# A change to a kernel

A Trainium2 kernel in raw Bass. Each change is traced through the code before it is run; then its result is given, and at the end why.

## The inputs

From the reference program:

~~~python
kernel_name = 'mk_adj_resnorm_d2_adj_r2_572d19'
_drawn_inputs = setup_inputs
def setup_inputs(seed: int=0):
    np.random.seed(seed)
    _w = jnp.asarray
    def _rec_inputs():
        import jax
        import jax.numpy as jnp
        _gk = jax.random.key(seed)
        x = -0.0002928 + 1 * jax.random.normal(jax.random.fold_in(_gk, 1), (8192, 128), jnp.float32)
        _a = jax.random.bernoulli(jax.random.fold_in(_gk, 2), 0.00195312, (8192, 8192))
        _a = jnp.logical_or(_a, jnp.swapaxes(_a, -1, -2))
        _a = jnp.logical_or(_a, jnp.eye(8192, dtype=bool))
        adj = _a.astype(jnp.int32)
        return (x, adj)
    x, adj = _rec_inputs()
    def _L0_gnn_setup():
        import jax, jax.numpy as jnp
        import numpy as np
        N = 8192
        F_IN = 128
        F_OUT = 128
        key = jax.random.key(seed)
        k1, k2, k3 = jax.random.split(key, 3)
        x = jax.random.normal(k1, (N, F_IN), dtype=jnp.float32)
        adj = jax.random.randint(k2, (N, N), 0, 2, dtype=jnp.int32)
        stdv = np.sqrt(6.0 / (2 * F_IN + F_OUT)).astype(np.float32)
        weight = jax.random.uniform(k3, (2 * F_IN, F_OUT), dtype=jnp.float32, minval=-stdv, maxval=stdv)
        bias = jnp.zeros((F_OUT,), dtype=jnp.float32)
        return {'x': x, 'adj': adj, 'weight': weight, 'bias': bias}
    _L0_gnn_all = _L0_gnn_setup()
    _L0_gnn_in = {k: v for k, v in _L0_gnn_all.items() if k in ('weight', 'bias')}
    del _L0_gnn_all
    def _L1_gnn_setup():
        import jax, jax.numpy as jnp
        import numpy as np
        N, IN_DIM, OUT_DIM = (4096, 128, 128)
        key = jax.random.key(seed)
        k1, k2, k3, k4 = jax.random.split(key, 4)
        x = jax.random.normal(k1, (N, IN_DIM), dtype=jnp.float32)
        adj = jax.random.randint(k2, (N, N), 0, 2, dtype=jnp.int32)
        W = jax.random.normal(k3, (OUT_DIM, IN_DIM), dtype=jnp.float32) / np.sqrt(IN_DIM)
        a = jax.random.normal(k4, (2 * OUT_DIM,), dtype=jnp.float32) / np.sqrt(2 * OUT_DIM)
        return {'x': x, 'adj': adj, 'W': W, 'a': a}
    _L1_gnn_all = _L1_gnn_setup()
    _L1_gnn_in = {k: v for k, v in _L1_gnn_all.items() if k in ('W', 'a')}
    del _L1_gnn_all
    return {'x': x, 'adj': adj, 'L0_gnn_weight': _L0_gnn_in['weight'], 'L0_gnn_bias': _L0_gnn_in['bias'], 'L1_gnn_W': _L1_gnn_in['W'], 'L1_gnn_a': _L1_gnn_in['a']}
def setup_inputs(seed=0):
    import zlib
    import numpy as np
    out = dict(_drawn_inputs(seed))
    spreads = {'L0_gnn_bias': (0.0, 0.1)}
    factors = {}
    for name, (base, spread) in spreads.items():
        noise = np.random.default_rng([zlib.crc32(name.encode()), seed]).standard_normal(out[name].shape)
        drawn = base * np.exp(spread * noise) if base else spread * noise
        out[name] = jnp.asarray(drawn.astype(out[name].dtype))
    for name, factor in factors.items():
        out[name] = (out[name] * factor).astype(out[name].dtype)
    return out
~~~

## The kernel

This version passes the check below. Parts that the changes do not touch are left out, as marked.

~~~python
import math
from contextlib import ExitStack
import concourse.bass as bass
from concourse import mybir
def bass_two_graph_layers(
    nc: bass.Bass,
    x: bass.AP,
    adj: bass.AP,
    w0: bass.AP,
    b0: bass.AP,
    w1: bass.AP,
    a1: bass.AP,
    out: bass.AP,
):
    fp32, fp16, fp8 = mybir.dt.float32, mybir.dt.float16, mybir.dt.float8e4
    i32, u32 = mybir.dt.int32, mybir.dt.uint32
    ALU, ACT, AX = mybir.AluOpType, mybir.ActivationFunctionType, mybir.AxisListType
    N, F = x.shape
    P = 128
    QUAD = 32
    NQ = P // QUAD
    BYTES = 4
    JQ = N // NQ
    NB = JQ // (QUAD * BYTES)
    NBLK = NB * BYTES
    TILES = N // P
    GROUP = 4
    GROUPS = TILES // GROUP
    TW = NB * P
    SLOTS = 3
    CHECKS = 2
    QUARTERS = 4
    QBLK = NBLK // QUARTERS
    HCOLS = F + 1
    XCOLS = 2 * F + 2
    LO = F + 1
    COUNT = F
    FIRST_INLINE = 3
    EARLY = FIRST_INLINE * GROUP
    def bands_of(g):
        return g - 1 if g >= FIRST_INLINE else 0
    XSCALE = 4096.0
    X_MAX, X_MIN = 15.0, 2.0 ** -14
    W_SHIFT = 8.0 * math.log(2.0)
    E_ABOVE = 3.0 * math.log(2.0)
    W_CAP = W_SHIFT + E_ABOVE + 0.01
    E_BELOW = 7.0
    W_NORM2 = 7.0
    EPS = 1e-5
    EDGE = [0x38, 0x38, 0x38, 0x40]
    BIT = [0x08, 0x10, 0x20, 0x40]
    BIT_SCALE = [2.0 ** -6, 2.0 ** -5, 2.0 ** -3, 1.0]
    def every_byte(b):
        return b * 0x01010101
    turns = [(GROUP * 0 + c) for c in range(GROUP)]
    for g in range(1, GROUPS // 2):
        for c in range(GROUP):
            turns += [GROUP * g + c, GROUP * (GROUPS - g) + c]
    turns += [GROUP * (GROUPS // 2) + c for c in range(GROUP)]
    loads = []
    for t in turns:
        if t // GROUP not in loads:
            loads.append(t // GROUP)
    turns_alone = [t for t in turns if bands_of(t // GROUP) == 0]
    turn_of = {t: u for u, t in enumerate(turns)}
    VERDICT = 8
    order_of = {g: j for j, g in enumerate(loads)}
    def last_turn(j):
        return turn_of[GROUP * loads[j] + GROUP - 1]
    packed_dram = nc.dram_tensor("packed_adj", (GROUPS, P, TW), u32, kind="Internal").ap()
    part_dram = nc.dram_tensor("partial_sums", (GROUPS, P, GROUP * HCOLS), fp32, kind="Internal").ap()
    h_dram = nc.dram_tensor("g_h_rows", (N, HCOLS), fp32, kind="Internal").ap()
    x1_dram = nc.dram_tensor("g_x1_rows", (N, F), fp32, kind="Internal").ap()
    e_dram = nc.dram_tensor("g_e_row", (TILES, P), fp32, kind="Internal").ap()
    adj_rows = adj.rearrange("(r g q c) (a j) -> g c a q r j", r=NQ, q=QUAD, c=BYTES, a=NQ)
    x_quarters = x.rearrange("(a s b w c) f -> s a w b (c f)", a=NQ, s=QUARTERS, b=NB // QUARTERS, w=QUAD, c=BYTES)
    out_groups = out.rearrange("(a g w c) f -> g a w c f", a=NQ, w=QUAD, c=BYTES)
    adj_tiles = adj.rearrange("(t p) j -> t p j", p=P)
    x_tiles = x.rearrange("(t p) f -> t p f", p=P)
    h_tiles = h_dram.rearrange("(t p) f -> t p f", p=P)
    x1_tiles = x1_dram.rearrange("(t p) f -> t p f", p=P)
    e_tiles = e_dram.rearrange("t (p o) -> t p o", o=1)
    e_row = e_dram.rearrange("(o t) p -> o (t p)", o=1)
    out_tiles = out.rearrange("(t p) f -> t p f", p=P)
    ctx = ExitStack()
    with ctx:
        def sb(name, shape, dt):
            return ctx.enter_context(nc.sbuf_tensor(name, shape, dt))
        def ps(name):
            return ctx.enter_context(nc.psum_tensor(name, [P, 512], fp32))
        def sem(name):
            return ctx.enter_context(nc.semaphore(name))
        adj_in = sb("adj_in", [P, SLOTS, 2, JQ], i32)
        edges = sb("edges", [P, 2, 2, JQ], fp8)
        edgesT = sb("edgesT", [P, 2, TW], u32)
        packed = sb("packed", [P, 2, TW], u32)
        parts0 = sb("parts0", [P, NBLK, XCOLS], fp16)
        parts1 = sb("parts1", [P, NBLK, XCOLS], fp16)
        x_all = sb("x_all", [P, NBLK, F], fp32)
        partial = sb("partial", [P, 2, GROUP, HCOLS], fp32)
        h_row = sb("h_row", [P, 2, GROUP, HCOLS], fp32)
        stray = sb("stray", [P, TW // CHECKS], u32)
        xb = sb("xb", [P, 4, F], fp32)
        agg_lo = sb("agg_lo", [P, HCOLS], fp32)
        agg = sb("agg", [P, 2, F], fp32)
        part_lo = sb("part_lo", [P, HCOLS], fp32)
        sum_lo = agg_lo
        zsum = part_lo
        z = sb("z", [P, 2, F], fp32)
        catT = sb("catT", [P, 2 * P], fp32)
        x1T = sb("x1T", [P, P], fp32)
        stats = sb("stats", [P, 2, 6], fp32)
        mean_var = sb("mean_var", [P, 2, 2], fp32)
        std = sb("std", [P, 2], fp32)
        rstd = sb("rstd", [P, 2], fp32)
        eps = sb("eps", [P, 1], fp32)
        rcount = sb("rcount", [P, 1], fp32)
        e_all = sb("e_all", [P, TILES], fp32)
        w0_sb = sb("w0_sb", [P, 2, F], fp32)
        w1_sb = sb("w1_sb", [P, F], fp32)
        w1T = sb("w1T", [P, HCOLS], fp32)
        a2_sb = sb("a2_sb", [P, 1], fp32)
        bias = sb("bias", [P, F], fp32)
        ident = sb("ident", [P, P], fp32)
        ones = sb("ones", [1, P], fp32)
        x_big = sb("x_big", [P, NBLK], fp32)
        gate = sb("gate", [P, 8], fp32)
        okay = sb("okay", [P, 4], fp32)
        top = sb("top", [1, 4], fp32)
        verdict = sb("verdict", [1, 4], fp32)
        flag = sb("flag", [1, 1], i32)
        shift = sb("shift", [P, 1], fp32)
        top_row = sb("top_row", [P, 1], fp32)
        adj_flat = adj_in[:, :, :, :].rearrange("p s g j -> p (s g j)")
        packed_in = adj_flat[:, 0:4 * TW].bitcast(u32).rearrange("p (s w) -> p s w", s=4)
        part_in = adj_flat[:, 4 * TW:4 * TW + 4 * GROUP * HCOLS].bitcast(fp32).rearrange("p (s n) -> p s n", s=4)
        y_out = edges[:, :, :, :].rearrange("p h r j -> p (h r j)").bitcast(fp32)\
            .rearrange("p (s c f) -> p s c f", s=4, c=GROUP)
        words_of_turn = [edgesT[:, 0, :], edgesT[:, 1, :], packed[:, 1, :], packed[:, 0, :]]
        g_adj = adj_flat[:, 0:N]
        g_rows = x_all[:, :, :].rearrange("p n f -> p (n f)")
        g_mat = parts1[:, :, :].rearrange("p n f -> p (n f)").bitcast(fp32).rearrange("p (n f) -> p n f", f=HCOLS)
        g_e = parts0[:, :, :].rearrange("p n f -> p (n f)").bitcast(fp32)[:, 0:N]
        g_blockT = edgesT[:, 0, 0:8 * P].bitcast(fp32).rearrange("p (s i) -> p s i", s=2)
        g_x = xb[:, 0, :]
        g_x1_row = xb[:, 1, :]
        g_h_row = h_row[:, 0, 0, :]
        g_y = y_out[:, 0, 0, :]
        ps_agg = [ps("ps_agg0"), ps("ps_agg1")]
        ps_part = ps("ps_part")
        ps_catT = ps("ps_catT")
        ps_y = ps("ps_y")
        ps_x1T = ps("ps_x1T")
        ps_h = ps("ps_h")
        ps_small = ps("ps_small")
        sums = [ps_agg[0], ps_agg[1], ps_part, ps_y]
        g_banks = [ps_agg[1], ps_small]
        s_x = [sem(f"x_landed{s}") for s in range(QUARTERS)]
        s_const = sem("weights_landed")
        s_fill = sem("constants_filled")
        s_id = sem("ident_cleared")
        s_w1T = sem("w1T_done")
        s_w1Tc = sem("w1T_copied")
        s_hi0 = sem("x_hi_made")
        s_lo0 = sem("x_lo_made")
        s_xbig = sem("x_extremes_made")
        s_norm = sem("w_norm_made")
        s_adj = [sem(f"adj_landed{s}") for s in range(SLOTS)]
        s_conv = sem("half_converted")
        s_trh = sem("half_transposed")
        s_check = sem("checked")
        s_pack = sem("tile_packed")
        s_pkst = sem("packed_stored")
        s_agg = sem("agg_summed")
        s_rdeg = sem("rdegree_made")
        s_aglo = sem("agg_lo_scaled")
        s_aggr = sem("agg_made")
        s_part = sem("partial_summed")
        s_partlo = sem("partial_lo_scaled")
        s_partk = sem("partial_made")
        s_partst = sem("partial_stored")
        s_xb = sem("x_plus_bias_made")
        s_catT = sem("catT_done")
        s_catTc = sem("catT_copied")
        s_y = sem("y_done")
        s_z = sem("z_made")
        s_bn = sem("bn_made")
        s_stats = sem("stats_made")
# ... lines 189 to 211 left out
        s_flag = sem("flag_made")
        s_pkld = [sem(f"packed_landed{s}") for s in range(5)]
        s_partld = [sem(f"partial_landed{s}") for s in range(4)]
        s_unp = sem("unpacked")
# ... lines 216 to 254 left out
        def wait(eng, semaphore, count):
            if not isinstance(count, int) or count > 0:
                eng.wait_ge(semaphore, count)
        def wait_apart(eng, *waits):
            waits = [(semaphore, count if isinstance(count, int) else eng.to_reg(count)) for semaphore, count in waits]
            eng.wait_ge(s_fill, 1)
            for semaphore, count in waits:
                wait(eng, semaphore, count)
        def on(t, lag):
            return 0 <= t - lag < TILES
        def inline(t):
            return EARLY <= t < TILES
        def contract(eng, bank, words, moving, blocks, first, last):
            rows = words.bitcast(fp8).rearrange("p (b i c) -> p b c i", i=P, c=BYTES)
            cols = moving.shape[2]
            for n in blocks:
                done = eng.matmul(bank[:, 0:cols], rows[:, n // BYTES, n % BYTES, :], moving[:, n, :],
                                  start=(n == first), stop=(n == last))
            return done
        def general_loop(eng, step):
            for layer in range(2):
                step(layer, 0)
                with eng.Fori(1, TILES) as t:
                    step(layer, t)
        def g_before(eng, layer, t):
            if layer == 0:
                wait(eng, g_hc, t)
            elif isinstance(t, int):
                eng.wait_ge(g_hc, TILES)
            else:
                eng.wait_ge(g_out, t)
        def exponents_at(g):
            return GROUP * g + 6 if g > 0 else 8
        def weighted_at(g):
            return exponents_at(g) + 1
        def weighted_lo_at(g):
            return exponents_at(g) + 2
        ALL_STORED = [16 * NQ * sum(1 for j in range(GROUPS - 1) if j % 4 == s) for s in range(4)]
        @block.sync
        def _(sp):
            for s in range(QUARTERS):
                for a in range(NQ):
                    sp.dma_start(x_all[QUAD * a:QUAD * (a + 1), QBLK * s:QBLK * (s + 1), :]
                                 .rearrange("p (b c) f -> p b (c f)", c=BYTES), x_quarters[s, a]).then_inc(s_x[s], 16)
            for t in range(TILES):
                for half in range(2):
                    n = 2 * t + half
                    wait(sp, s_conv, n - SLOTS + 1)
                    for a in (0, 2, 1, 3):
                        sp.dma_start(adj_in[QUAD * a:QUAD * (a + 1), n % SLOTS, :, :],
                                     adj_rows[t // GROUP, t % GROUP, a, :, 2 * half:2 * half + 2, :])\
                            .then_inc(s_adj[n % SLOTS], 16)
            def load_group(j):
                g, s = loads[j], (j - 1) % 4
                words = slice(bands_of(g) * P, TW)
                sp.wait_ge(s_pkst, 16 * (g + 1))
                sp.dma_start(packed_in[:, s, words], packed_dram[g][:, words]).then_inc(s_pkld[s], 16)
                if bands_of(g):
                    sp.wait_ge(s_partst, 16 * (g - FIRST_INLINE + 1))
                    sp.dma_start(part_in[:, s, :], part_dram[g]).then_inc(s_partld[s], 16)
            def store_group(j):
                sp.wait_ge(s_out, last_turn(j) + 1)
                for r in range(NQ):
                    sp.dma_start(out_groups[loads[j], r], y_out[QUAD * r:QUAD * (r + 1), j % 4, :, :])\
                        .then_inc(s_outst[j % 4], 16)
            sp.wait_ge(s_pkst, 16 * (GROUPS - 1))
            sp.dma_start(packed[:, 0, :], packed_dram[0]).then_inc(s_pkld[4], 16)
            sp.wait_ge(s_conv, 2 * TILES)
            for j in range(1, 5):
                load_group(j)
            store_group(0)
            for j in range(1, GROUPS - 1, 2):
                if j + 4 < GROUPS:
                    sp.wait_ge(s_unp, last_turn(j + 1) + 1)
                    sp.wait_ge(s_sum1r, last_turn(j + 1) + 1)
                    load_group(j + 4)
                    if j + 5 < GROUPS:
                        load_group(j + 5)
                store_group(j)
                store_group(j + 1)
            j = GROUPS - 1
            sp.wait_ge(s_out, TILES - 1)
            for r in range(NQ):
                sp.dma_start(out_groups[loads[j], r, :, 0:GROUP - 1, :],
                             y_out[QUAD * r:QUAD * (r + 1), j % 4, 0:GROUP - 1, :]).then_inc(s_outl, 16)
            sp.wait_ge(s_out, TILES)
            for r in range(NQ // 2):
                sp.dma_start(out_groups[loads[j], r, :, GROUP - 1, :],
                             y_out[QUAD * r:QUAD * (r + 1), j % 4, GROUP - 1, :]).then_inc(s_outl, 16)
            for s in range(4):
                sp.wait_ge(s_outst[s], ALL_STORED[s])
            sp.wait_ge(s_outl, 16 * 2 * NQ)
            sp.wait_ge(s_flag, 1)
            general = sp.value_load(flag[0:1, 0:1], min_val=0, max_val=1)
            with sp.If(general == 0):
                pass
            with sp.Else():
                def step(layer, t):
                    g_before(sp, layer, t)
                    if isinstance(t, int) and layer == 0:
                        sp.wait_ge(s_sum1, TILES)
                        sp.dma_start(g_mat[:, :, 0:F], x.rearrange("(n p) f -> p n f", p=P)).then_inc(g_matl, 16)
                    if isinstance(t, int) and layer == 1:
                        sp.wait_ge(g_hst, 48 * TILES)
                        sp.dma_start(g_mat[:, :, 0:F], h_dram[:, 0:F].rearrange("(n p) f -> p n f", p=P))\
                            .then_inc(g_matl, 16)
                        sp.dma_start(g_e, e_row.to_broadcast([P, N])).then_inc(g_matl, 16)
                    sp.dma_start(g_adj, adj_tiles[t]).then_inc(g_landed, 16)
                    sp.dma_start(g_x, (x_tiles if layer == 0 else x1_tiles)[t]).then_inc(g_xrow, 16)
                general_loop(sp, step)
        @block.scalar
        def _(act):
            act.dma_start(w1_sb[:, :], w1).then_inc(s_const, 16)
            act.dma_start(w0_sb[:, :, :], w0.rearrange("(c p) f -> p c f", p=P)).then_inc(s_const, 16)
            act.dma_start(a2_sb[:, :], a1[F:2 * F].rearrange("(p o) -> p o", o=1)).then_inc(s_const, 16)
            act.dma_start(bias[:, :], b0.rearrange("(o f) -> o f", o=1).to_broadcast([P, F])).then_inc(s_const, 16)
            act.wait_ge(s_w1T, 1)
            act.activation(w1T[:, 0:F + 1], ps_small[:, 0:F + 1], ACT.Copy).then_inc(s_w1Tc, 1)
            act.wait_ge(s_fill, 1)
            for s in range(QUARTERS):
                blk = slice(QBLK * s, QBLK * (s + 1))
                act.wait_ge(s_x[s], 16 * NQ)
                act.activation(parts0[:, blk, 0:F], x_all[:, blk, :], ACT.Copy, scale=XSCALE).then_inc(s_hi0, 1)
            def convert(t, half):
                n = 2 * t + half
                act.wait_ge(s_adj[n % SLOTS], 16 * NQ * (n // SLOTS + 1))
                wait(act, s_trh, n - 1)
                act.activation(edges[:, half, :, :], adj_in[:, n % SLOTS, :, :], ACT.Copy,
                               scale=2.0 if t % GROUP == GROUP - 1 else 1.0, saturate=False).then_inc(s_conv, 1)
            def copy_catT(t):
                act.wait_ge(s_catT, t + 1)
                wait(act, s_y, t)
                act.activation(catT[:, :], ps_catT[:, 0:2 * P], ACT.Copy).then_inc(s_catTc, 1)
            def copy_x1T(t):
                act.wait_ge(s_x1T, t + 1)
                wait(act, s_h, t)
                act.activation(x1T[:, :], ps_x1T[:, 0:P], ACT.Copy).then_inc(s_x1Tc, 1)
            def copy_h(t):
                act.wait_ge(s_h, t + 1)
                wait(act, s_lo1, t // GROUP - 1)
                act.activation(h_row[:, t // GROUP % 2, t % GROUP, :], ps_h[:, 0:HCOLS], ACT.Copy).then_inc(s_hc, 1)
            def deviation(t):
                act.wait_ge(s_stats, t + 1)
                wait(act, s_rstd, t)
                act.activation(std[:, 0:1], mean_var[:, 0, 1:2], ACT.Sqrt, bias=eps[:, :]).then_inc(s_std, 1)
            def weights(g):
                e = h_row[:, g % 2, :, F]
                act.wait_ge(s_exponent, g + 1)
                act.activation(e, e, ACT.Exp).then_inc(s_w, 1)
            def weighted_hi(g):
                act.wait_ge(s_wh, g + 1)
                act.activation(parts1[:, GROUP * g:GROUP * (g + 1), 0:HCOLS], h_row[:, g % 2, :, :], ACT.Copy)\
                    .then_inc(s_hi1, 1)
            convert(0, 0)
            convert(0, 1)
            for t in range(TILES + 2):
                if on(t, 2):
                    deviation(t - 2)
                if on(t + 1, 0):
                    convert(t + 1, 0)
                if on(t, 1):
                    copy_catT(t - 1)
                if on(t, 2):
                    copy_x1T(t - 2)
                if on(t + 1, 0):
                    convert(t + 1, 1)
                if on(t, 2):
                    copy_h(t - 2)
                for g in range(GROUPS - 1):
                    if t == exponents_at(g):
                        weights(g)
# ... lines 426 to 441 left out
            for r in range(NQ // 2, NQ):
                act.dma_start(out_groups[loads[GROUPS - 1], r, :, GROUP - 1, :],
                              y_out[QUAD * r:QUAD * (r + 1), (GROUPS - 1) % 4, GROUP - 1, :]).then_inc(s_outl, 16)
            act.wait_ge(s_flag, 1)
            general = act.value_load(flag[0:1, 0:1], min_val=0, max_val=1)
            with act.If(general == 0):
                pass
            with act.Else():
                def step(layer, t):
                    u = TILES * layer + t
                    if layer == 1:
                        act.wait_ge(g_masked, t + 1)
                        act.activation(g_rows, g_rows, ACT.Exp, bias=shift[:, :]).then_inc(g_exp, 1)
                    for c in range(NBLK // 4):
                        act.wait_ge(g_T, NBLK // 4 * u + c + 1)
# ... lines 457 to 461 left out
                    act.wait_ge(g_stats, u + 1)
                    act.activation(std[:, 0:1], mean_var[:, 0, 1:2], ACT.Sqrt, bias=eps[:, :]).then_inc(g_std, 1)
                    if layer == 0:
                        act.wait_ge(g_x1T, t + 1)
# ... lines 466 to 471 left out
        def _(pe):
# ... lines 473 to 490 left out
            def transpose_cat(t):
                pe.wait_ge(s_aggr, t + 1)
                wait(pe, s_catTc, t)
                pe.transpose(ps_catT[:, 0:P], agg[:, t % 2, :], ident[:, :])
                pe.transpose(ps_catT[:, P:2 * P], x_all[:, t, :], ident[:, :]).then_inc(s_catT, 1)
            def transpose_x1(t):
                pe.wait_ge(s_x1, t + 1)
                wait(pe, s_x1Tc, t)
                pe.transpose(ps_x1T[:, 0:P], x_all[:, t, :], ident[:, :]).then_inc(s_x1T, 1)
            def project(t):
                pe.wait_ge(s_catTc, t + 1)
                wait(pe, s_z, t)
                pe.matmul(ps_y[:, 0:F], catT[:, 0:P], w0_sb[:, 0, :], start=True, stop=False)
                pe.matmul(ps_y[:, 0:F], catT[:, P:2 * P], w0_sb[:, 1, :], start=False, stop=True).then_inc(s_y, 1)
            def hidden(t):
                if t == 0:
                    pe.wait_ge(s_w1Tc, 1)
                pe.wait_ge(s_x1Tc, t + 1)
                wait(pe, s_hc, t)
                pe.matmul(ps_h[:, 0:HCOLS], x1T[:, :], w1T[:, 0:HCOLS], start=True, stop=True).then_inc(s_h, 1)
            def second_layer_inline(t):
                bands = bands_of(t // GROUP)
                pe.wait_ge(s_lo1, bands)
                wait(pe, s_partk, t - EARLY)
                contract(pe, ps_part, edgesT[:, t % 2, :], parts1, range(0, bands * GROUP), 0, bands * GROUP - 1)\
                    .then_inc(s_part, 1)
            def second_layer(u, blocks):
                first = GROUP * bands_of(turns[u] // GROUP)
                last = contract(pe, sums[u % 4], words_of_turn[u % 4], parts1, blocks, first, NBLK - 1)
                if blocks[-1] == NBLK - 1:
                    last.then_inc(s_sum1, 1)
            for t in range(TILES):
# ... lines 523 to 537 left out
                if t == 7:
                    pe.wait_ge(s_neg, 1)
                    pe.matmul(ps_small[:, 0:1], ones[0:1, :], verdict[0:1, 2:3], start=True, stop=True)\
                        .then_inc(s_bc, 1)
            pe.wait_ge(s_lo1, GROUPS - 2)
            pe.wait_ge(s_unp, 1)
            pe.wait_ge(s_aggr, TILES - 1)
# ... lines 545 to 550 left out
            second_layer(0, range(44, 56))
            pe.wait_ge(s_lo1, GROUPS - 1)
            second_layer(0, range(56, 60))
            transpose_x1(TILES - 1)
# ... lines 555 to 558 left out
            pe.wait_ge(s_unp, 3)
            pe.wait_ge(s_partk, TILES - EARLY)
            second_layer(2, range(0, 60))
            pe.wait_ge(s_lo1, GROUPS)
            for u in range(3):
                second_layer(u, range(60, NBLK))
            for u in range(3, TILES):
                pe.wait_ge(s_unp, u + 1)
                if u == 3:
                    pe.wait_ge(s_z, TILES)
                else:
                    pe.wait_ge(s_sum1r, u - 3)
# ... lines 571 to 588 left out
                    def blocks_product(c):
                        pe.wait_ge(g_Tc, NBLK // 4 * u + c + 1)
                        for b in range(4):
                            n = 4 * c + b
                            last = pe.matmul(ps_agg[0][:, 0:HCOLS], g_blockT[:, c % 2, b * P:(b + 1) * P],
                                             g_mat[:, n, :], start=(n == 0), stop=(n == NBLK - 1))
                        last.then_inc(g_used, 1)
# ... lines 596 to 621 left out
        def _(dve):
# ... lines 623 to 625 left out
            dve.wait_ge(s_norm, 1)
            dve.tensor_reduce(gate[:, 6:7], z[:, 0, :], AX.X, ALU.add).then_inc(s_norm, 1)
            dve.wait_ge(s_fill, 1)
            for s in range(QUARTERS):
                blk = slice(QBLK * s, QBLK * (s + 1))
                dve.wait_ge(s_hi0, s + 1)
                dve.scalar_tensor_tensor(parts0[:, blk, LO:LO + F], x_all[:, blk, :], XSCALE, parts0[:, blk, 0:F],
                                         ALU.mult, ALU.subtract).then_inc(s_lo0, 1)
            def transpose_half(t, half):
                dve.wait_ge(s_conv, 2 * t + half + 1)
                wait(dve, s_agg, t - 1)
                if inline(t - 2):
                    dve.wait_ge(s_part, t - 2 - EARLY + 1)
                src = edges[:, half, :, :].bitcast(u32).rearrange("p r (b w) -> p r b w", b=NB)
                dst = edgesT[:, t % 2, :].rearrange("p (b r i) -> p r b i", b=NB, r=NQ)
                dve.transpose(dst[:, 2 * half], src[:, 0])
                dve.transpose(dst[:, 2 * half + 1], src[:, 1]).then_inc(s_trh, 1)
            def check_and_pack(t):
                g, c = t // GROUP, t % GROUP
                dve.wait_ge(s_trh, 2 * t + 2)
                width = TW // CHECKS
                def check(part):
                    wait(dve, s_check, CHECKS * t + part)
                    dve.scalar_tensor_tensor(stray[:, :], edgesT[:, t % 2, part * width:(part + 1) * width],
                                             every_byte(0xFF ^ EDGE[c]), stray[:, :],
                                             ALU.bitwise_and, ALU.bitwise_or).then_inc(s_check, 1)
# ... lines 652 to 655 left out
                if c == 0:
                    wait(dve, s_pkst, 16 * (g - 1))
                    dve.tensor_single_scalar(word, bits, every_byte(BIT[c]), ALU.bitwise_and).then_inc(s_pack, 1)
                else:
                    dve.wait_ge(s_pack, t)
                    dve.scalar_tensor_tensor(word, bits, every_byte(BIT[c]), word, ALU.bitwise_and,
                                             ALU.bitwise_or).then_inc(s_pack, 1)
                check(1)
            def degree(t):
                dve.wait_ge(s_agg, t + 1)
                wait(dve, s_aggr, t)
                dve.reciprocal(rcount[:, :], ps_agg[t % 2][:, COUNT:COUNT + 1]).then_inc(s_rdeg, 1)
            def mean_lo(t):
                dve.wait_ge(s_rdeg, t + 1)
                dve.tensor_scalar(agg_lo[:, 0:F], ps_agg[t % 2][:, LO:LO + F], rcount[:, :], None, ALU.mult)\
                    .then_inc(s_aglo, 1)
            def mean(t):
                dve.wait_ge(s_aglo, t + 1)
                wait(dve, s_catT, t - 1)
                dve.scalar_tensor_tensor(agg[:, t % 2, :], ps_agg[t % 2][:, 0:F], rcount[:, :], agg_lo[:, 0:F],
                                         ALU.mult, ALU.add).then_inc(s_aggr, 1)
            def residual(t):
                dve.wait_ge(s_y, t + 1)
                dve.wait_ge(s_xb, t + 1)
                wait(dve, s_x1, t)
                dve.tensor_tensor(z[:, t % 2, :], ps_y[:, 0:F], xb[:, t % 4, :], ALU.add).then_inc(s_z, 1)
            def moments(t):
                dve.wait_ge(s_z, t + 1)
                dve.bn_stats(stats[:, 0, :], z[:, t % 2, :]).then_inc(s_bn, 1)
            def moments_joined(t):
                wait_apart(dve, (s_bn, t + 1))
                dve.bn_aggr(mean_var[:, 0, :], stats[:, 0, :]).then_inc(s_stats, 1)
            def normed(t):
                dve.wait_ge(s_std, t + 1)
                dve.reciprocal(rstd[:, 0:1], std[:, 0:1]).then_inc(s_rstd, 1)
                dve.wait_ge(s_rstd, t + 1)
                dve.wait_ge(s_catT, t + 1)
                dve.wait_ge(s_xbig, t // QBLK + 1)
                dve.tensor_scalar(x_all[:, t, :], z[:, t % 2, :], mean_var[:, 0, 0:1], rstd[:, 0:1],
                                  ALU.subtract, ALU.mult).then_inc(s_x1, 1)
            def keep_partial(t):
                g, c = t // GROUP, t % GROUP
                dve.wait_ge(s_part, t - EARLY + 1)
                wait(dve, s_partk, t - EARLY)
                dve.tensor_scalar(part_lo[:, :], ps_part[:, LO:LO + HCOLS], BIT_SCALE[c], None, ALU.mult)\
                    .then_inc(s_partlo, 1)
                dve.wait_ge(s_partlo, t - EARLY + 1)
                if c == 0:
                    wait(dve, s_partst, 16 * (g - FIRST_INLINE - 1))
                dve.scalar_tensor_tensor(partial[:, g % 2, c, :], ps_part[:, 0:HCOLS], BIT_SCALE[c], part_lo[:, :],
                                         ALU.mult, ALU.add).then_inc(s_partk, 1)
            def exponents(g):
                e = h_row[:, g % 2, :, F]
                dve.wait_ge(s_hc, GROUP * (g + 1))
                dve.wait_ge(s_shift, 1)
                dve.tensor_copy(e_all[:, GROUP * g:GROUP * (g + 1)], e).then_inc(s_e, 1)
                dve.wait_ge(s_e, g + 1)
                dve.tensor_scalar(e, e, shift[:, :], W_CAP, ALU.add, ALU.min).then_inc(s_exponent, 1)
            def weighted(g):
                rows = h_row[:, g % 2, :, 0:F]
                dve.wait_ge(s_w, g + 1)
                dve.tensor_tensor(rows, rows, h_row[:, g % 2, :, F:F + 1].to_broadcast([P, GROUP, F]), ALU.mult)\
                    .then_inc(s_wh, 1)
            def weighted_lo(g):
                blk = slice(GROUP * g, GROUP * (g + 1))
                dve.wait_ge(s_hi1, g + 1)
                dve.tensor_tensor(parts1[:, blk, LO:LO + HCOLS], h_row[:, g % 2, :, :], parts1[:, blk, 0:HCOLS],
                                  ALU.subtract).then_inc(s_lo1, 1)
            def first_max():
                dve.wait_ge(s_hc, GROUP)
                dve.tensor_reduce(gate[:, 7:8], h_row[:, 0, :, F], AX.X, ALU.max).then_inc(s_max0, 1)
            def first_shift():
                dve.wait_ge(s_max0T, 1)
                dve.tensor_reduce(top[0:1, 3:4], ps_small[0:1, 0:P], AX.X, ALU.max).then_inc(s_top0, 1)
                dve.wait_ge(s_top0, 1)
                dve.tensor_scalar(verdict[0:1, 2:3], top[0:1, 3:4], -1.0, W_SHIFT, ALU.mult, ALU.add)\
                    .then_inc(s_neg, 1)
            def keep_shift():
                dve.wait_ge(s_bc, 1)
                dve.tensor_copy(shift[:, :], ps_small[:, 0:1]).then_inc(s_shift, 1)
            def extremes(s):
                blk = slice(QBLK * s, QBLK * (s + 1))
                dve.tensor_reduce(x_big[:, blk], x_all[:, blk, :], AX.X, ALU.max, apply_absolute_value=True)\
                    .then_inc(s_xbig, 1)
# ... lines 740 to 780 left out
            def unpack(u):
# ... lines 782 to 784 left out
                if j == 0:
                    source = packed[:, 0, :]
                    if c == 0:
                        dve.wait_ge(s_pkld[4], 16)
                else:
                    source = packed_in[:, (j - 1) % 4, :]
                    if c == 0:
                        dve.wait_ge(s_pkld[(j - 1) % 4], 16 * ((j - 1) // 4 + 1))
                if u == 0:
                    dve.wait_ge(s_agg, TILES - 1)
                    dve.wait_ge(s_part, TILES - 1 - EARLY)
                elif u == 1:
                    dve.wait_ge(s_agg, TILES)
                    dve.wait_ge(s_part, TILES - EARLY)
                elif u == 2:
                    dve.wait_ge(s_pkst, 16 * GROUPS)
                elif u == 3:
                    dve.wait_ge(s_unp, 3)
# ... lines 803 to 806 left out
            def sum_rows(u):
# ... lines 808 to 811 left out
                if bands_of(g):
# ... lines 813 to 816 left out
                    dve.tensor_tensor(zsum[:, :], bank[:, LO:LO + HCOLS], part_in[:, s, c * HCOLS:(c + 1) * HCOLS],
                                      ALU.add).then_inc(s_padd, 1)
                    dve.wait_ge(s_padd, adds_before(u) + 1)
                    dve.tensor_tensor(zsum[:, :], bank[:, 0:HCOLS], zsum[:, :], ALU.add).then_inc(s_sum1r, 1)
                else:
                    dve.wait_ge(s_lo1c, u + 1 - adds_before(u))
                    dve.tensor_tensor(zsum[:, :], bank[:, 0:HCOLS], sum_lo[:, :], ALU.add).then_inc(s_sum1r, 1)
            def denominator(u):
                dve.wait_ge(s_sum1r, u + 1)
                dve.reciprocal(rcount[:, :], zsum[:, COUNT:COUNT + 1]).then_inc(s_rden, 1)
            def attended(u):
                dve.wait_ge(s_rden, u + 1)
                wait(dve, s_out, u - 1)
                dve.scalar_tensor_tensor(z[:, u % 2, :], zsum[:, 0:F], rcount[:, :], x_all[:, turns[u], :],
                                         ALU.mult, ALU.add).then_inc(s_z1, 1)
            def moments1(u):
                dve.wait_ge(s_z1, u + 1)
                dve.bn_stats(stats[:, u % 2, :], z[:, u % 2, :]).then_inc(s_bn1, 1)
            def moments1_joined(u):
                wait_apart(dve, (s_bn1, u + 1))
                dve.bn_aggr(mean_var[:, u % 2, :], stats[:, u % 2, :]).then_inc(s_st1, 1)
            def scale1(u):
                s = u % 2
                dve.wait_ge(s_std1, u + 1)
                dve.reciprocal(rstd[:, s:s + 1], std[:, s:s + 1]).then_inc(s_rstd1, 1)
            def rows_out(u):
                g, c = turns[u] // GROUP, turns[u] % GROUP
                j = order_of[g]
                dve.wait_ge(s_rstd1, u + 1)
                if c == 0:
                    wait(dve, s_outst[j % 4], 16 * NQ * (j // 4))
                dve.tensor_scalar(y_out[:, j % 4, c, :], z[:, u % 2, :], mean_var[:, u % 2, 0:1],
                                  rstd[:, u % 2:u % 2 + 1], ALU.subtract, ALU.mult).then_inc(s_out, 1)
            def partials_in_slot(j):
                return sum(1 for i in range(1, j + 1) if (i - 1) % 4 == (j - 1) % 4 and bands_of(loads[i]))
            def adds_before(u):
                return sum(1 for v in range(u) if bands_of(turns[v] // GROUP))
            def gates():
# ... lines 855 to 865 left out
                dve.tensor_reduce(gate[:, 2:3], okay[:, :], AX.X, ALU.min, negate=True)
                dve.wait_ge(s_e, GROUPS)
                dve.tensor_reduce(gate[:, 0:1], e_all[:, :], AX.X, ALU.max)
                dve.tensor_reduce(gate[:, 1:2], e_all[:, :], AX.X, ALU.min, negate=True).then_inc(s_gate, 1)
            def judge():
# ... lines 871 to 880 left out
                dve.wait_ge(s_vord, 2)
                dve.tensor_scalar(flag[0:1, :], verdict[0:1, 3:4], 1.0, None, ALU.add).then_inc(s_flag, 1)
            for t in range(TILES):
                step(t)
# ... lines 885 to 916 left out
            with dve.Else():
                dve.wait_ge(s_out, TILES)
                def step(layer, t):
# ... lines 920 to 922 left out
                    def link(ins):
                        n[0] += 1
                        ins.then_inc(g_chain[layer], 1)
                        wait_apart(dve, (g_chain[layer], steps * t + n[0]))
# ... lines 927 to 930 left out
                    else:
                        if isinstance(t, int):
                            dve.wait_ge(g_matl, 16 * 3)
                        link(dve.tensor_scalar(g_rows, g_adj, 0.0, -1e38, ALU.is_equal, ALU.mult))
                        link(dve.tensor_tensor(g_rows, g_rows, g_e, ALU.add))
                        link(dve.tensor_reduce(top_row[:, :], g_rows, AX.X, ALU.max))
                        dve.tensor_scalar(shift[:, :], top_row[:, :], -1.0, None, ALU.mult).then_inc(g_masked, 1)
                        dve.wait_ge(g_exp, t + 1)
                        dve.scalar_tensor_tensor(g_rows, g_adj, 0.0, g_rows, ALU.not_equal, ALU.mult)\
# ... lines 940 to 943 left out
                    if layer == 0:
                        dve.tensor_scalar(agg[:, 0, :], ps_agg[0][:, 0:F], rcount[:, :], None, ALU.mult)\
                            .then_inc(g_agg, 1)
                        dve.wait_ge(g_ysum, t + 1)
                        link(dve.tensor_tensor(z[:, 0, :], ps_y[:, 0:F], bias[:, :], ALU.add))
                        link(dve.tensor_tensor(z[:, 0, :], z[:, 0, :], g_x, ALU.add))
                    else:
                        link(dve.scalar_tensor_tensor(z[:, 0, :], ps_agg[0][:, 0:F], rcount[:, :], g_x,
                                                      ALU.mult, ALU.add))
                    link(dve.bn_stats(stats[:, 0, :], z[:, 0, :]))
                    dve.bn_aggr(mean_var[:, 0, :], stats[:, 0, :]).then_inc(g_stats, 1)
                    dve.wait_ge(g_std, u + 1)
                    link(dve.reciprocal(rstd[:, 0:1], std[:, 0:1]))
                    if layer == 0:
                        wait(dve, g_hst, 48 * t)
                        dve.tensor_scalar(g_x1_row, z[:, 0, :], mean_var[:, 0, 0:1], rstd[:, 0:1],
                                          ALU.subtract, ALU.mult).then_inc(g_x1, 1)
                    else:
                        wait(dve, g_outst, 16 * t)
                        dve.tensor_scalar(g_y, z[:, 0, :], mean_var[:, 0, 0:1], rstd[:, 0:1],
                                          ALU.subtract, ALU.mult).then_inc(g_out, 1)
                    assert n[0] == steps, n[0]
                general_loop(dve, step)
        @block.gpsimd
        def _(pool):
            pool.memset(ident[:, :], 0.0).then_inc(s_id, 1)
            pool.memset(ones[:, :], 1.0)
            pool.memset(eps[:, :], EPS)
            pool.memset(parts0[:, :, COUNT:COUNT + 1], XSCALE)
            pool.wait_ge(s_id, 1)
            pool.affine_select(out=ident[:, :], in_=ident[:, :], compare_op=ALU.not_equal, fill=1.0, base=0,
                               pattern=[[-1, P]], channel_multiplier=1).then_inc(s_fill, 1)
            pool.wait_ge(s_const, 16 * 4)
            for s in range(QUARTERS):
                pool.wait_ge(s_x[s], 16 * NQ)
            def add_bias(t):
                wait(pool, s_z, t - 3)
                pool.tensor_tensor(xb[:, t % 4, :], x_all[:, t, :], bias[:, :], ALU.add).then_inc(s_xb, 1)
            def store_group(g):
                words = slice(bands_of(g) * P, TW)
                pool.wait_ge(s_pack, GROUP * (g + 1))
                wait(pool, s_pkst, 16 * g)
                pool.dma_start(packed_dram[g][:, words], packed[:, g % 2, words]).then_inc(s_pkst, 16)
            def store_partial(g):
                pool.wait_ge(s_partk, GROUP * (g + 1) - EARLY)
                wait(pool, s_partst, 16 * (g - FIRST_INLINE))
                pool.dma_start(part_dram[g], partial[:, g % 2, :, :].rearrange("p c f -> p (c f)"))\
                    .then_inc(s_partst, 16)
            add_bias(0)
            add_bias(1)
            for t in range(TILES + 2):
                if on(t + 2, 0):
                    add_bias(t + 2)
                if t % GROUP == 0 and t > 0:
                    store_group(t // GROUP - 1)
                if t % GROUP == 1 and t // GROUP > FIRST_INLINE:
                    store_partial(t // GROUP - 1)
            pool.wait_ge(s_flag, 1)
            general = pool.value_load(flag[0:1, 0:1], min_val=0, max_val=1)
            with pool.If(general == 0):
                pass
            with pool.Else():
                pool.wait_ge(s_sum1, TILES)
                pool.memset(g_mat[:, :, F:F + 1], 1.0).then_inc(g_ones, 1)
                def step(layer, t):
                    if layer == 0:
                        pool.wait_ge(g_hc, t + 1)
                        pool.dma_start(h_tiles[t], g_h_row).then_inc(g_hst, 16)
                        pool.dma_start(e_tiles[t], g_h_row[:, F:F + 1]).then_inc(g_hst, 16)
                        pool.dma_start(x1_tiles[t], g_x1_row).then_inc(g_hst, 16)
                    else:
                        pool.wait_ge(g_out, t + 1)
                        pool.dma_start(out_tiles[t], g_y).then_inc(g_outst, 16)
                general_loop(pool, step)
                pool.wait_ge(g_outst, 16 * TILES)
_INS = ['x', 'adj', 'L0_gnn_weight', 'L0_gnn_bias', 'L1_gnn_W', 'L1_gnn_a']
def kernel(**inputs):
# ... lines 1021 to 1026 left out
    for name in _INS:
        a = _np.ascontiguousarray(inputs[name])
        arrays[f"in_{name}_dram"] = a
        args.append(nc.dram_tensor(f"in_{name}_dram", a.shape, _mybir.dt.from_np(a.dtype), kind="ExternalInput").ap())
    out_shape = inputs['x'].shape
    args.append(nc.dram_tensor("out_0_dram", out_shape, _mybir.dt.float32, kind="ExternalOutput").ap())
# ... lines 1033 to 1036 left out
~~~

## The check

Each version is built for the chip and then run in the instruction-level simulator with its race detector on. The run must end, and the outputs must be finite and agree with the reference within bounds. A version can fail by a data race, a semaphore race, a deadlock, NaN or inf, wrong values, a read of memory that it has not written, or a refusal by the build. The simulator fills memory that was never written with NaN and refuses most reads of bytes that still belong to an earlier tile.

## Change 1, to the kernel above

~~~diff
--- before.py
+++ after.py
@@ -72,7 +72,7 @@
     h_dram = nc.dram_tensor("g_h_rows", (N, HCOLS), fp32, kind="Internal").ap()
     x1_dram = nc.dram_tensor("g_x1_rows", (N, F), fp32, kind="Internal").ap()
     e_dram = nc.dram_tensor("g_e_row", (TILES, P), fp32, kind="Internal").ap()
-    adj_rows = adj.rearrange("(r g q c) (a j) -> g c a q r j", r=NQ, q=QUAD, c=BYTES, a=NQ)
+    adj_chunks = adj.rearrange("i (a j) -> (i a) j", a=NQ)
     x_quarters = x.rearrange("(a s b w c) f -> s a w b (c f)", a=NQ, s=QUARTERS, b=NB // QUARTERS, w=QUAD, c=BYTES)
     out_groups = out.rearrange("(a g w c) f -> g a w c f", a=NQ, w=QUAD, c=BYTES)
     adj_tiles = adj.rearrange("(t p) j -> t p j", p=P)
@@ -123,6 +123,7 @@
         bias = sb("bias", [P, F], fp32)
         ident = sb("ident", [P, P], fp32)
         ones = sb("ones", [1, P], fp32)
+        chunk = sb("chunk", [P, 1], u32)
         x_big = sb("x_big", [P, NBLK], fp32)
         gate = sb("gate", [P, 8], fp32)
         okay = sb("okay", [P, 4], fp32)
@@ -166,6 +167,7 @@
         s_xbig = sem("x_extremes_made")
         s_norm = sem("w_norm_made")
         s_adj = [sem(f"adj_landed{s}") for s in range(SLOTS)]
+        s_chunk = sem("chunk_numbers_made")
         s_conv = sem("half_converted")
         s_trh = sem("half_transposed")
         s_check = sem("checked")
@@ -296,14 +298,19 @@
                 for a in range(NQ):
                     sp.dma_start(x_all[QUAD * a:QUAD * (a + 1), QBLK * s:QBLK * (s + 1), :]
                                  .rearrange("p (b c) f -> p b (c f)", c=BYTES), x_quarters[s, a]).then_inc(s_x[s], 16)
-            for t in range(TILES):
-                for half in range(2):
-                    n = 2 * t + half
-                    wait(sp, s_conv, n - SLOTS + 1)
-                    for a in (0, 2, 1, 3):
-                        sp.dma_start(adj_in[QUAD * a:QUAD * (a + 1), n % SLOTS, :, :],
-                                     adj_rows[t // GROUP, t % GROUP, a, :, 2 * half:2 * half + 2, :])\
-                            .then_inc(s_adj[n % SLOTS], 16)
+            def store_group(g):
+                words = slice(bands_of(g) * P, TW)
+                sp.wait_ge(s_pack, GROUP * (g + 1))
+                wait(sp, s_pkst, 16 * g)
+                sp.dma_start(packed_dram[g][:, words], packed[:, g % 2, words]).then_inc(s_pkst, 16)
+            def store_partial(g):
+                sp.wait_ge(s_partk, GROUP * (g + 1) - EARLY)
+                wait(sp, s_partst, 16 * (g - FIRST_INLINE))
+                sp.dma_start(part_dram[g], partial[:, g % 2, :, :].rearrange("p c f -> p (c f)")).then_inc(s_partst, 16)
+            for g in range(GROUPS):
+                store_group(g)
+                if g >= FIRST_INLINE:
+                    store_partial(g)
             def load_group(j):
                 g, s = loads[j], (j - 1) % 4
                 words = slice(bands_of(g) * P, TW)
@@ -312,7 +319,7 @@
                 if bands_of(g):
                     sp.wait_ge(s_partst, 16 * (g - FIRST_INLINE + 1))
                     sp.dma_start(part_in[:, s, :], part_dram[g]).then_inc(s_partld[s], 16)
-            def store_group(j):
+            def store_rows(j):
                 sp.wait_ge(s_out, last_turn(j) + 1)
                 for r in range(NQ):
                     sp.dma_start(out_groups[loads[j], r], y_out[QUAD * r:QUAD * (r + 1), j % 4, :, :])\
@@ -322,7 +329,7 @@
             sp.wait_ge(s_conv, 2 * TILES)
             for j in range(1, 5):
                 load_group(j)
-            store_group(0)
+            store_rows(0)
             for j in range(1, GROUPS - 1, 2):
                 if j + 4 < GROUPS:
                     sp.wait_ge(s_unp, last_turn(j + 1) + 1)
@@ -330,8 +337,8 @@
                     load_group(j + 4)
                     if j + 5 < GROUPS:
                         load_group(j + 5)
-                store_group(j)
-                store_group(j + 1)
+                store_rows(j)
+                store_rows(j + 1)
             j = GROUPS - 1
             sp.wait_ge(s_out, TILES - 1)
             for r in range(NQ):
@@ -377,7 +384,7 @@
                 act.activation(parts0[:, blk, 0:F], x_all[:, blk, :], ACT.Copy, scale=XSCALE).then_inc(s_hi0, 1)
             def convert(t, half):
                 n = 2 * t + half
-                act.wait_ge(s_adj[n % SLOTS], 16 * NQ * (n // SLOTS + 1))
+                act.wait_ge(s_adj[n % SLOTS], 16 * 2 * (n // SLOTS + 1))
                 wait(act, s_trh, n - 1)
                 act.activation(edges[:, half, :, :], adj_in[:, n % SLOTS, :, :], ACT.Copy,
                                scale=2.0 if t % GROUP == GROUP - 1 else 1.0, saturate=False).then_inc(s_conv, 1)
@@ -966,6 +973,10 @@
                 general_loop(dve, step)
         @block.gpsimd
         def _(pool):
+            for a in range(NQ):
+                pool.iota(chunk[QUAD * a:QUAD * (a + 1), :], pattern=[[0, 1]], base=a,
+                          channel_multiplier=NQ * BYTES).then_inc(s_chunk, 1)
+                pool.wait_ge(s_chunk, a + 1)
             pool.memset(ident[:, :], 0.0).then_inc(s_id, 1)
             pool.memset(ones[:, :], 1.0)
             pool.memset(eps[:, :], EPS)
@@ -973,31 +984,30 @@
             pool.wait_ge(s_id, 1)
             pool.affine_select(out=ident[:, :], in_=ident[:, :], compare_op=ALU.not_equal, fill=1.0, base=0,
                                pattern=[[-1, P]], channel_multiplier=1).then_inc(s_fill, 1)
+            def add_bias(t):
+                wait(pool, s_z, t - 3)
+                pool.tensor_tensor(xb[:, t % 4, :], x_all[:, t, :], bias[:, :], ALU.add).then_inc(s_xb, 1)
+            def load_half(n):
+                t, half = n // 2, n % 2
+                g, c = t // GROUP, t % GROUP
+                wait(pool, s_conv, n - SLOTS + 1)
+                for r in range(2):
+                    first_row = JQ * (2 * half + r) + P * g + c
+                    pool.indirect_dma_start(adj_in[:, n % SLOTS, r, :], None, adj_chunks,
+                                            bass.IndirectOffsetOnAxis(chunk[:, 0:1], 0),
+                                            element_offset=first_row * N).then_inc(s_adj[n % SLOTS], 16)
+            for n in range(SLOTS):
+                load_half(n)
             pool.wait_ge(s_const, 16 * 4)
             for s in range(QUARTERS):
                 pool.wait_ge(s_x[s], 16 * NQ)
-            def add_bias(t):
-                wait(pool, s_z, t - 3)
-                pool.tensor_tensor(xb[:, t % 4, :], x_all[:, t, :], bias[:, :], ALU.add).then_inc(s_xb, 1)
-            def store_group(g):
-                words = slice(bands_of(g) * P, TW)
-                pool.wait_ge(s_pack, GROUP * (g + 1))
-                wait(pool, s_pkst, 16 * g)
-                pool.dma_start(packed_dram[g][:, words], packed[:, g % 2, words]).then_inc(s_pkst, 16)
-            def store_partial(g):
-                pool.wait_ge(s_partk, GROUP * (g + 1) - EARLY)
-                wait(pool, s_partst, 16 * (g - FIRST_INLINE))
-                pool.dma_start(part_dram[g], partial[:, g % 2, :, :].rearrange("p c f -> p (c f)"))\
-                    .then_inc(s_partst, 16)
             add_bias(0)
             add_bias(1)
-            for t in range(TILES + 2):
-                if on(t + 2, 0):
-                    add_bias(t + 2)
-                if t % GROUP == 0 and t > 0:
-                    store_group(t // GROUP - 1)
-                if t % GROUP == 1 and t // GROUP > FIRST_INLINE:
-                    store_partial(t // GROUP - 1)
+            for t in range(TILES - 2):
+                for n in (2 * t + 3, 2 * t + 4):
+                    load_half(n)
+                add_bias(t + 2)
+            load_half(2 * TILES - 1)
             pool.wait_ge(s_flag, 1)
             general = pool.value_load(flag[0:1, 0:1], min_val=0, max_val=1)
             with pool.If(general == 0):
~~~

### Trace

1. The diff, in order.
- `adj_rows` gives way to `adj_chunks`, a view of `adj` of shape (32768, 2048).
- A new SBUF tensor `chunk` [P, 1] u32, and a new semaphore `s_chunk`.
- SP loses the `adj_in` loads and gains `store_group(g)` and `store_partial(g)` for 16 groups, all placed before the load of `packed[:, 0, :]`. Semaphores touched: `s_pack`, `s_pkst`, `s_partk`, `s_partst`.
- SP's old `store_group(j)` is renamed `store_rows(j)`, at three call sites.
- ACT's `convert` waits for 16 * 2 per slot use in place of 16 * NQ.
- Pool gains four `iota` instructions, `load_half(n)` with two indirect DMAs each, and a new main loop. It loses the stores.

2. Space, in bytes per partition. The large tensors are 49152 + 8192 + 16384 + 16384 + 33024 + 33024 + 32768 = 188928. `partial`, `h_row`, `stray` and `xb` add 4128 + 4128 + 4096 + 2048, giving 203328. `agg_lo`, `agg`, `part_lo`, `z`, `catT` and `x1T` add 4616, giving 207944. `stats` through `rcount` add 88 and `e_all` 256, giving 208288. The weights and `a2_sb` add 2056, giving 210344. `bias`, `ident` and `ones` add 1536 and `x_big` 256, giving 212136. `gate` through `top_row` add 92, giving 212228. `chunk` makes it 212232, below about 212,800. Rounding every small tensor up to 32 bytes adds about 400 and still fits.

3. Do the gather addresses match? The old view puts row 2048r + 128g + 4q + c, column chunk a, on partition 32a + q. The new index is a + 16q, in units of 2048 elements, so 16q * 2048 = 4q * 8192, which is 4q rows, and a selects the chunk. The offset is `first_row * N` with `first_row = JQ * (2 * half + r) + P * g + c`. For n = 5 (t = 2, half = 1), r = 0: row 4096 + 0 + 2, as before. For n = 127, r = 1: 6144 + 1920 + 3 = 8067, plus 4 * 31 = 8191, the last row. The match is exact if `iota` counts channels from the start of its slice. The Trainium skill does not say how `channel_multiplier` counts; a count from partition 0 would push quadrant 3 beyond the tensor, so this remains a small risk.

4. Who writes `chunk` before it is read? Four `iota` writes cover partitions 0 to 127. Each is followed by `pool.wait_ge(s_chunk, a + 1)`, so all four have completed before the first indirect DMA. The indirect form belongs on GpSimd, as issued here.

5. Can `s_adj` be met too early? Each half posts 2 * 16 on slot n % 3. For n = 3, the load waits `s_conv` >= 1, so conversion 0 has already seen 32 on slot 0; conversion 3 then waits for 64. For n = 127, slot 1, use 42: the wait is 32 * 43, and the load waited `s_conv` >= 125, meaning conversion 124 (the same slot) was done. Only one use of a slot is ever in flight, and the two DMAs are counted to their full sum. Closed.

6. Are all halves loaded, and can Pool block itself? Loads 0 to 2 come first, then t = 0 gives 3 and 4, t = 61 gives 125 and 126, and `load_half(127)` ends it. `add_bias` covers 0, 1 and 2 to 63. Middle trip t = 30: loads 63 and 64 wait `s_conv` 61 and 62, then `add_bias(32)` waits `s_z` 29, that is z(28). ACT runs `deviation(28)` before `convert(31, 0)`, so z(28) cannot need conversions from tile 31 on. Halves through 61 are already issued. No cycle comes from this queue.

7. `xb` reuse: `add_bias(t)` overwrites the slot of t - 4 after `s_z` >= t - 3, which covers z(t - 4). `add_bias` reads `x_all` only after all `s_x` waits, and `normed(t)` writes it after z(t). Closed.

8. Reuse of `adj_in` by `packed_in`: SP still waits `s_conv` >= 128 before `load_group(1)`, and every conversion follows its landed load. Closed.

9. Steady-state stores on SP. `store_group(5)` waits `s_pack` 24; `store_partial(5)` waits `s_partk` 12, which is tile 23. DVE's pack of group 7, c = 0, waits `s_pkst` 96, so groups 0 to 5 stored. SP reaches group 5's store after `store_partial(4)`, needing only tile 19's partial. `keep_partial` at g = 7 waits `s_partst` 48, partials 3 to 5, all of earlier tiles. No cycle in the middle.

10. The end of the store loop. Formerly SP went from the `adj_in` loads to `sp.wait_ge(s_pkst, 16 * (GROUPS - 1))`, then loaded `packed[:, 0, :]` with `s_pkld[4]`. That needed only group 14 stored, by another queue. Now `store_partial(15)` stands before that load and waits `s_partk` >= 64 - 12 = 52, the partial of tile 63. Is that partial made without `s_pkld[4]`?

11. `unpack(0)` waits `s_pkld[4]` >= 16. Its other waits are `s_agg` >= 63 and `s_part` >= 51, so it is written to run once tile 62 is finished with `edgesT[:, 0, :]`, before tile 63 has been summed. Only `unpack(1)` asks for `s_part` 52. `keep_partial(63)` begins with `s_part` >= 52. Were it ahead of `unpack(0)` on DVE, the weaker 51 would serve nothing.

12. PE points the same way. After its loop it waits `s_unp` >= 1, then `s_aggr` >= 63, starts `second_layer(0, ...)`, and asks for `s_partk` 52 only after `s_unp` 3, ahead of turn 2, which reuses `ps_part`. The design treats tile 63's partial as available late and the first unpack as early filler.

13. With that order the ring is: DVE stops in `unpack(0)` for `s_pkld[4]`; SP has not issued that load because `store_partial(15)` waits `s_partk` 52; the 52nd increment is `keep_partial(63)`, behind `unpack(0)` on DVE's in-order queue. PE stops at `s_unp` 1 as well. Nothing else raises `s_partk`. The calls of `unpack(0)` and `keep_partial(63)` lie in left-out parts of `step` and the DVE tail, so their order is inferred from the waits, not read. `s_pack` 64 for `store_group(15)` has the same shape and a weaker claim.

14. If the partial came first instead, the remaining SP order holds: `load_group` waits `s_partst` counts issued earlier by the same queue, and `store_rows` keeps its old waits.

15. Weighing. Addresses, slot reuse and semaphore sums close. The riskiest alteration is the load of `packed_dram[0]` placed behind `store_partial(15)`. No printed line closes it, and the 51/52 pair suggests a ring that would stall on every schedule. The `iota` base is a lesser doubt. The forecast is a hang near tile 63, with real uncertainty because the call order is not printed.

Verdict before the run: it deadlocks (chance of passing: 42 in 100).

### Result

The version deadlocked.

~~~text
DeadlockException: Deadlock detected!
simulate(): machine quiescent with 5 timeline(s) still parked — deadlock:
  Core 0: SP waits for DVE, DVE waits for SP.
  The program has branches, so an instruction said to be still to come may never run.
  Core 0: SP is stuck at I-151 (EventSemaphore, just before kernel.py:309): partial_made (Sem128) is 51 and must be >= 52. DVE I-15326 (TensorScalarPtr, kernel.py:712) would add 1, but comes 18 instructions after I-15295, where DVE is stuck.
  Core 0: DVE is stuck at I-15295 (EventSemaphore, just before kernel.py:812): packed_landed4 (Sem165) is 0 and must be >= 16. SP I-154 (DMACopy, kernel.py:328) would add 16, but comes 2 instructions after I-151, where SP is stuck.
  Core 0: PE is stuck at I-9023 (EventSemaphore, just before kernel.py:273): unpacked (Sem170) is 0 and must be >= 1. DVE I-15296 (TensorScalarPtr, kernel.py:812) would add 1, but comes 1 instruction after I-15295, where DVE is stuck; 63 more instructions would add to it.
  Core 0: PL is stuck at I-17957 (TensorLoad, kernel.py:1012): flag_made (Sem160) is 0 and must be >= 1. DVE I-15571 (TensorScalarPtr, kernel.py:889) would add 1, but comes 160 instructions after I-15295, where DVE is stuck.
  Core 0: ACT is stuck at I-1568 (EventSemaphore, just before kernel.py:406): stats_made (Sem136) is 62 and must be >= 63. DVE I-15313 (BNStatsAggregate, kernel.py:694) would add 1, but comes 11 instructions after I-15295, where DVE is stuck; 1 more instruction would add to it.
~~~

## Trying a fix

Steps 10 and 13 name this ring: SP waits for `partial_made` 52 in `store_partial(15)`, ahead of the load that raises `packed_landed4` to 16; DVE waits for that load 18 instructions before its 52nd increment. The load has to precede only that last partial store.

~~~diff
--- before.py
+++ after.py
@@ -310,5 +310,5 @@
             for g in range(GROUPS):
                 store_group(g)
-                if g >= FIRST_INLINE:
+                if FIRST_INLINE <= g < GROUPS - 1:
                     store_partial(g)
             def load_group(j):
@@ -327,4 +327,5 @@
             sp.wait_ge(s_pkst, 16 * (GROUPS - 1))
             sp.dma_start(packed[:, 0, :], packed_dram[0]).then_inc(s_pkld[4], 16)
+            store_partial(GROUPS - 1)
             sp.wait_ge(s_conv, 2 * TILES)
             for j in range(1, 5):
~~~

SP had already passed `store_group(15)`, so it can issue the load, whose wait for `s_pkst` 240 covers the store of slot 0. DVE then reaches the 52nd partial, and `store_partial(15)` still precedes `load_group(2)`, which needs `s_partst` 208. No tensor or count changes. What remains is a fault the stall hid: gather values compared only at the end, or a left-out wait between the first unpack and that partial. Chance of passing: 91 in 100.

The patched version passed the check.

The run confirms that moving the last partial store behind the load ends the stall and that no second fault shows in the simulator; the patched version was not run on a chip. The patch cures the fault and keeps the change. The load still stands behind `store_group(15)` and its `s_pack` 64 wait, which the load itself does not need.

## Why change 1 failed

No queue may wait ahead of the transfer that its awaited producer needs; the rule comes from the code's in-order queues and the message. Before change 1 Pool stored the partials, while SP issued the load after `sp.wait_ge(s_pkst, 16 * (GROUPS - 1))`, with no wait on `s_partk`. A chip would hang too, since the cycle is in the program's own waits. That was not run.

The trace in hindsight. The forecast was right, and by the real cause. Steps 10 and 13 decided it. Step 1 miscounts in saying that SP gains `store_partial(g)` for 16 groups, since `if g >= FIRST_INLINE` leaves 13, groups 3 to 15. Steps 11 to 13 inferred the order of `unpack(0)` and `keep_partial(63)` from the 51/52 waits because the calls are left out; the message confirms it, and also that PE stops at the first unpack. The `s_pack` 64 wait of `store_group(15)`, given "a weaker claim", was passed: SP is stuck on `partial_made` after it, and the patched version passes with that store still ahead of the load. The doubt of step 3 about how `iota` counts channels is settled for the check by the patched version, which keeps those lines.

To carry over. When stores move from one queue to another, compare each moved wait with every load that follows it there, above all in the last trip: check whether the producer it waits for stands behind a consumer of one of those loads.
